# A change to a kernel

A Trainium2 kernel in raw Bass. Each change is traced through the code before it is run; then its result is given, and at the end why.

## The inputs

From the reference program:

~~~python
kernel_name = 'mk_prb_d1_jaxref_r8_8b841f'
~~~

The reference program's inputs, by name, type and shape:

~~~text
L0_attn_x: float32 [4, 1024, 128]
L0_attn_W_in: float32 [128, 128]
L0_attn_Kx: float32 [64, 1, 3]
L0_attn_Kz: float32 [64, 1, 3]
L0_attn_W_xproj: float32 [24, 64]
L0_attn_W_dt: float32 [64, 8]
L0_attn_b_dt: float32 [64]
L0_attn_A_log: float32 [64, 8]
L0_attn_D: float32 [64]
L0_attn_W_out: float32 [128, 128]
L0_ffn_w12: float32 [8, 512, 128]
L0_ffn_w3: float32 [8, 128, 256]
L0_ffn_gate_w: float32 [8, 128]
~~~

## The kernel

This version passes the check below. Parts that the changes do not touch are left out, as marked.

~~~python
from contextlib import ExitStack
import concourse.bass as bass
from concourse import mybir
ALU = mybir.AluOpType
ACT = mybir.ActivationFunctionType
AX_X = mybir.AxisListType.X
F32 = mybir.dt.float32
F32R = mybir.dt.float32r
P = 128
GROUP = 512
TILES = GROUP // P
LN_EPS = 1e-5
CLIP_MIN = 1e-4
A_MIN = 1e-4
PRE_MAX = 20.0
LOWEST = -3.0e38
GATE_STEPS = 16
RSTD_STEPS = 5
MARGIN_STEP = 8
class Stage:
    def __init__(self, sem, per, base=0):
        self.sem, self.per, self.base = sem, per, base
    def at(self, window, done):
        return window * self.per + (self.base + done)
def mixer_moe_kernel(nc, x, w_in_t, conv_taps, wx_bc_t, wx_dt, w_dt_t, b_dt, a_log, d_skip, w_out_y, w_out_yz,
                     w12_t, w3_t, gate_t, select, ident, rank_key, out):
    BATCHES, L, D = x.shape
    GROUPS = L // GROUP
    EXPERTS, H2 = w12_t.shape[1:]
    HB = H2 // 2 // P
    UNITS = EXPERTS
    HALVES = HB
    INNER = w_out_yz.shape[0] // 2
    NJ = a_log.shape[1]
    DTR = wx_dt.shape[0]
    DSTATE = wx_bc_t.shape[1] // 2
    assert D == P and 2 * INNER == P and GROUPS == 2 and HB == 2
    x_v = x.rearrange("b (g t p) d -> b g p t d", g=GROUPS, p=P)
    out_v = out.rearrange("b (g t p) d -> b g p t d", g=GROUPS, p=P)
    with ExitStack() as ctx:
        def sb(name, shape, dt=F32):
            return ctx.enter_context(nc.sbuf_tensor(name, shape, dt))
        def stage(name, per, base=0):
            return Stage(ctx.enter_context(nc.semaphore(name)), per, base)
        def event(name):
            return ctx.enter_context(nc.semaphore(name))
# ... lines 47 to 51 left out
        win_hi = sb("win_hi", [P, P], F32R)
        win_lo = sb("win_lo", [P, P], F32R)
# ... lines 54 to 79 left out
        x_sb = [sb(f"x_sb{s}", [P, TILES, D]) for s in range(2)]
        xt_hi = [sb(f"xt_hi{s}", [P, GROUP], F32R) for s in range(2)]
        xt_lo = [sb(f"xt_lo{s}", [P, GROUP], F32R) for s in range(2)]
        gates = [sb(f"gates{s}", [P, TILES, EXPERTS]) for s in range(2)]
        h_in = [sb(f"h_in{s}", [P, GROUP + 2]) for s in range(2)]
        acc = [sb(f"acc{s}", [P, TILES, D]) for s in range(2)]
        bn = sb("bn", [P, TILES, 6])
# ... lines 87 to 94 left out
        score = sb("score", [P, TILES, EXPERTS])
# ... lines 96 to 112 left out
        bc = sb("bc", [P, GROUP])
# ... lines 114 to 120 left out
        mix = sb("mix", [P, TILES, D])
        h_ps = [ctx.enter_context(nc.psum_tensor(f"h_ps{a}", [P, 2, GROUP], F32)) for a in range(2)]
        y_ps = [ctx.enter_context(nc.psum_tensor(f"y_ps{s}", [P, TILES, D], F32)) for s in range(2)]
        s_ps = [ctx.enter_context(nc.psum_tensor(f"s_ps{s}", [P, GROUP], F32)) for s in range(2)]
        small_loaded = event("small_loaded")
        late_loaded = event("late_loaded")
        w12_loaded = [event(f"w12_loaded{e}") for e in range(EXPERTS)]
        w3_loaded = event("w3_loaded")
        x_loaded = [event(f"x_loaded{s}") for s in range(2)]
        consts_set = event("consts_set")
        win_hi_done = event("win_hi_done")
        win_lo_done = event("win_lo_done")
# ... lines 133 to 137 left out
        w_comb_full = event("w_comb_full")
        wp_done = event("wp_done")
        w_out_done = event("w_out_done")
        bn_done = stage("bn_done", TILES, TILES)
        rstd_step = stage("rstd_step", RSTD_STEPS, RSTD_STEPS)
        xn_done = stage("xn_done", TILES, TILES)
        xt_full = stage("xt_full", 1, 1)
        xt_hi_done = stage("xt_hi_done", 1, 1)
        xt_lo_done = stage("xt_lo_done", 1, 1)
        score_full = stage("score_full", 1, 1)
        h_in_full = stage("h_in_full", 1, 1)
        h_in_done = stage("h_in_done", 1, 1)
        gate_stepped = stage("gate_stepped", GATE_STEPS, GATE_STEPS)
        lean_done = stage("lean_done", 1, 1)
        h_full = stage("h_full", UNITS * HALVES)
        silu_done = stage("silu_done", UNITS * HALVES)
        hid_done = stage("hid_done", UNITS * HALVES, 2)
        y_full = stage("y_full", UNITS, 2)
        gated_done = stage("gated_done", UNITS, 2)
        acc_done = stage("acc_done", UNITS + 1, 2)
# ... lines 158 to 161 left out
        bc_tanh_done = stage("bc_tanh_done", 1)
# ... lines 163 to 169 left out
        bx_done = stage("bx_done", NJ)
# ... lines 171 to 174 left out
        mix_full = stage("mix_full", 1)
        mix_done = stage("mix_done", 1, 1)
        block = ctx.enter_context(nc.Block())
        USES = ["xt", "score", "h_in", "proj"] + [f"bc{n}" for n in range(2 * NJ)] + ["mix"]
        def bank(g, use):
            return s_ps[(g * len(USES) + USES.index(use)) % 2]
        comb_ps = bank(-1, "proj")
        def flat(t):
            return t[:, :, :].rearrange("p t d -> p (t d)")
        SMALL = ((id_sb, ident), (win_f, w_in_t), (gate_f, gate_t), (key_sb, rank_key))
        LATE = ((sel_f, select), (taps, conv_taps), (wx_dt_sb, wx_dt), (w_dt_sb, w_dt_t), (b_dt_sb, b_dt),
                (a_in, a_log), (d_sb, d_skip), (wy_in, w_out_y), (wyz_in, w_out_yz), (wx_bc_sb, wx_bc_t))
        @block.sync
        def _(sp):
# ... lines 189 to 191 left out
            sp.dma_start(w12_f[:, 0, :], w12_t[:, 0, :]).then_inc(w12_loaded[0], 16)
            for dst, src in LATE:
                sp.dma_start(dst[:], src).then_inc(late_loaded, 16)
            for e in range(1, EXPERTS):
                sp.dma_start(w12_f[:, e, :], w12_t[:, e, :]).then_inc(w12_loaded[e], 16)
            sp.dma_start(x_sb[1][:, :, :], x_v[0, 1]).then_inc(x_loaded[1], 16)
            sp.dma_start(w3_sb[:, :, :, :], w3_t).then_inc(w3_loaded, 16)
            with sp.Fori(0, BATCHES) as i:
                for g in range(GROUPS):
                    w = i * GROUPS + g
                    sp.wait_ge(acc_done.sem, acc_done.at(w, 1))
                    sp.dma_start(x_sb[g][:, :, :], x_v[(i + 1) % BATCHES, g]).then_inc(x_loaded[g], 16)
                    sp.wait_ge(acc_done.sem, acc_done.at(w, UNITS + 1))
                    sp.dma_start(out_v[i, g], acc[g][:, :, :]).then_inc(out_stored[g], 16)
            for g in range(GROUPS):
                sp.wait_ge(out_stored[g], 16 * (BATCHES + 1))
                sp.wait_ge(x_loaded[g], 16 * (BATCHES + 1))
        @block.gpsimd
        def _(pool):
            for st in (hid_done, y_full, gated_done, acc_done, mix_done):
                pool.sem_inc(st.sem, st.base)
            for s in range(2):
                pool.sem_inc(out_stored[s], 16)
            nc.gpsimd.memset(wp[:, :], 0.0).then_inc(consts_set, 1)
            nc.gpsimd.memset(power[:, :], -0.5).then_inc(consts_set, 1)
            nc.gpsimd.memset(quarter[:, :], 0.25).then_inc(consts_set, 1)
            nc.gpsimd.memset(h_in[0][:, 0:1], 0.0).then_inc(consts_set, 1)
# ... lines 219 to 233 left out
                nc.gpsimd.tensor_tensor(var_eps[:, :], square_sum[:, :], gap_sq[:, :], ALU.add).then_inc(rstd_step.sem, 1)
                pool.wait_ge(rstd_step.sem, rstd_step.at(w, 4))
                nc.gpsimd.tensor_tensor(rstd[:, :], var_eps[:, :], power[:, :], ALU.pow).then_inc(rstd_step.sem, 1)
            inverse_deviation(-1)
            with pool.Fori(0, BATCHES) as i:
                for g in range(GROUPS):
                    w = i * GROUPS + g
# ... lines 241 to 248 left out
                    def sum_pair(p):
                        pool.wait_ge(c_state_done.sem, c_state_done.at(w, 2 * p + 2))
                        nc.gpsimd.tensor_tensor(bx[2 * p][:, :], bx[2 * p][:, :], bx[2 * p + 1][:, :],
                                                ALU.add).then_inc(state_sum_step.sem, 1)
                    inverse_deviation(w)
                    for u in range(UNITS):
                        add_expert(u)
                        if u == 5:
                            sum_pair(0)
                        if u == 6:
                            sum_pair(1)
                            pool.wait_ge(state_sum_step.sem, state_sum_step.at(w, 2))
                            nc.gpsimd.tensor_tensor(bx[0][:, :], bx[0][:, :], bx[2][:, :], ALU.add).then_inc(state_sum_step.sem, 1)
                    pool.wait_ge(mix_done.sem, mix_done.at(w, 1))
                    pool.wait_ge(acc_done.sem, acc_done.at(w, UNITS))
                    nc.gpsimd.tensor_tensor(flat(acc[g]), flat(acc[g]), flat(mix), ALU.add).then_inc(acc_done.sem, 1)
        @block.scalar
        def _(act):
            def keep_xt_hi(w, slot, ps):
                act.wait_ge(xt_full.sem, xt_full.at(w, 1))
                nc.scalar.copy(xt_hi[slot][:, :], ps[:, :]).then_inc(xt_hi_done.sem, 1)
            def keep_h_in(w, slot, ps, halo):
                act.wait_ge(h_in_full.sem, h_in_full.at(w, 1))
                last = nc.scalar.copy(h_in[slot][:, 1:GROUP + 1], ps[:, :])
# ... lines 273 to 276 left out
            def lean_to_best(w):
                act.wait_ge(gate_stepped.sem, gate_stepped.at(w, MARGIN_STEP + 1))
                nc.scalar.activation(lean[:, :], margin[:, :], ACT.Tanh, scale=0.5).then_inc(lean_done.sem, 1)
            keep_xt_hi(-1, 0, bank(-1, "xt"))
            act.wait_ge(small_loaded, 16 * len(SMALL))
            nc.scalar.copy(win_hi[:, :], win_f[:, :])
            nc.scalar.copy(gate_hi[:, :], gate_f[:, :]).then_inc(win_hi_done, 1)
            act.wait_ge(w12_loaded[0], 16)
            nc.scalar.copy(w12_hi[:, 0, :], w12_f[:, 0, :]).then_inc(w12_hi_done, 1)
            keep_h_in(-1, 0, bank(-1, "h_in"), False)
            act.wait_ge(late_loaded, 16 * len(LATE))
            nc.scalar.copy(sel_r[INNER:P, :, :], sel_f[INNER:P, :, :]).then_inc(sel_done, 1)
            act.wait_ge(consts_set, 1)
# ... lines 290 to 299 left out
            for e in range(1, EXPERTS):
                act.wait_ge(w12_loaded[e], 16)
                nc.scalar.copy(w12_hi[:, e, :], w12_f[:, e, :]).then_inc(w12_hi_done, 1)
            lean_to_best(-1)
            with act.Fori(0, BATCHES) as i:
                for g in range(GROUPS):
                    w = i * GROUPS + g
                    def silu(u, a):
                        act.wait_ge(h_full.sem, h_full.at(w, HALVES * u + a + 1))
                        nc.scalar.activation(g_sb[a][:, :], h_ps[a][:, 0, :], ACT.Silu).then_inc(silu_done.sem, 1)
# ... lines 310 to 314 left out
                    def bc_tanh():
                        act.wait_ge(proj_full.sem, proj_full.at(w, 1))
                        nc.scalar.activation(bc[INNER:P, :], bank(g, "proj")[INNER:P, :], ACT.Tanh).then_inc(bc_tanh_done.sem, 1)
# ... lines 318 to 326 left out
                            nc.scalar.activation(decay[j][:, :], delta[:, :], ACT.Exp, scale=a_neg[:, j:j + 1]).then_inc(decay_done.sem, 1)
                    for u in range(UNITS):
                        silu(u, 0)
                        if u == 1:
                            keep_xt_hi(w, 1 - g, bank(g, "xt"))
                        silu(u, 1)
                        if u == 1:
                            keep_h_in(w, 1 - g, bank(g, "h_in"), g == 0)
                        if u == 2:
                            conv_silu()
                        if u == 3:
                            bc_tanh()
                            nc.scalar.preload_act_table_set("natural_log_exp_and_others")
                            softplus()
                            decay_exp()
                            nc.scalar.preload_act_table_set("silu_and_others")
                        if u == 6:
                            lean_to_best(w)
        @block.vector
        def _(dve):
            def statistics(w, slot, loads):
                dve.wait_ge(x_loaded[slot], loads * 16)
                for t in range(TILES):
                    nc.vector.bn_stats(bn[:, t, :], x_sb[slot][:, t, :]).then_inc(bn_done.sem, 1)
            def normalise(w, slot):
                dve.wait_ge(rstd_step.sem, rstd_step.at(w, RSTD_STEPS))
                for t in range(TILES):
                    nc.vector.tensor_scalar(xn[:, t, :], x_sb[slot][:, t, :], mean[:, t:t + 1], rstd[:, t:t + 1],
                                            ALU.subtract, ALU.mult).then_inc(xn_done.sem, 1)
            def keep_xt_lo(w, slot, ps):
                dve.wait_ge(xt_hi_done.sem, xt_hi_done.at(w, 1))
                nc.vector.tensor_tensor(xt_lo[slot][:, :], ps[:, :], xt_hi[slot][:, :].bitcast(F32), ALU.subtract).then_inc(xt_lo_done.sem, 1)
            def wide(t):
                return t[:, :].unsqueeze(2).to_broadcast([P, TILES, EXPERTS])
            def gate_step(w, slot, ps, n):
# ... lines 362 to 390 left out
                elif n > 0 and m == 4:
                    last = nc.vector.tensor_tensor(one_hot[k][:, :, :], keyed[k][:, :, :], wide(key_max[k]), ALU.is_equal)
                last.then_inc(gate_stepped.sem, 1)
            statistics(-1, 0, 1)
            normalise(-1, 0)
            keep_xt_lo(-1, 0, bank(-1, "xt"))
            dve.wait_ge(win_hi_done, 1)
            nc.vector.tensor_tensor(win_lo[:, :], win_f[:, :], win_hi[:, :].bitcast(F32), ALU.subtract)
            nc.vector.tensor_tensor(gate_lo[:, :], gate_f[:, :], gate_hi[:, :].bitcast(F32), ALU.subtract).then_inc(win_lo_done, 1)
            dve.wait_ge(w12_hi_done, 1)
            nc.vector.tensor_tensor(w12_lo[:, 0, :], w12_f[:, 0, :], w12_hi[:, 0, :].bitcast(F32), ALU.subtract).then_inc(w12_lo_done, 1)
            gate_step(-1, 0, bank(-1, "score"), 0)
            dve.wait_ge(late_loaded, 16 * len(LATE))
            nc.vector.scalar_tensor_tensor(out=a_abs[:, :], in0=a_in[:, :], scalar=-1.0, in1=a_in[:, :],
                                           op0=ALU.mult, op1=ALU.max).then_inc(a_dve_step, 1)
# ... lines 406 to 413 left out
            for e in range(1, EXPERTS):
                dve.wait_ge(w12_hi_done, e + 1)
                nc.vector.tensor_tensor(w12_lo[:, e, :], w12_f[:, e, :], w12_hi[:, e, :].bitcast(F32), ALU.subtract).then_inc(w12_lo_done, 1)
                for n in range(2 * e - 1, 2 * e + 1):
                    gate_step(-1, 0, bank(-1, "score"), n)
            for n in range(2 * EXPERTS - 1, GATE_STEPS):
                gate_step(-1, 0, bank(-1, "score"), n)
            with dve.Fori(0, BATCHES) as i:
                for g in range(GROUPS):
                    w = i * GROUPS + g
                    def product(u, a):
                        dve.wait_ge(silu_done.sem, silu_done.at(w, HALVES * u + a + 1))
                        dve.wait_ge(y_full.sem, y_full.at(w, u - 1))
                        nc.vector.tensor_tensor(hid[u % 2][a][:, :], h_ps[a][:, 1, :], g_sb[a][:, :], ALU.mult).then_inc(hid_done.sem, 1)
                    def gate(u):
                        dve.wait_ge(y_full.sem, y_full.at(w, u + 1))
                        dve.wait_ge(acc_done.sem, acc_done.at(w, u - 1 if u > 1 else u - 2))
                        if u == 0:
                            dve.wait_ge(gate_stepped.sem, gate_stepped.at(w - 1, GATE_STEPS))
                        nc.vector.tensor_tensor(gated[u % 2][:, :, :], y_ps[u % 2][:, :, :],
                                                gates[g][:, :, u].unsqueeze(2).to_broadcast([P, TILES, D]), ALU.mult).then_inc(gated_done.sem, 1)
                    def convolve():
                        dve.wait_ge(h_in_done.sem, h_in_done.at(w, 1))
                        nc.vector.tensor_scalar(conv[:, :], h_in[g][:, 0:GROUP], taps[:, 0:1], None, ALU.mult).then_inc(conv_stepped.sem, 1)
                        for k in range(1, 3):
                            dve.wait_ge(conv_stepped.sem, conv_stepped.at(w, k))
                            nc.vector.scalar_tensor_tensor(out=conv[:, :], in0=h_in[g][:, k:k + GROUP], scalar=taps[:, k:k + 1],
                                                           in1=conv[:, :], op0=ALU.mult, op1=ALU.add).then_inc(conv_stepped.sem, 1)
                    def keep_pre():
                        dve.wait_ge(proj_full.sem, proj_full.at(w, 1))
                        nc.vector.tensor_scalar(pre[:, :], bank(g, "proj")[0:INNER, :], b_dt_sb[:, 0:1], PRE_MAX,
                                                ALU.add, ALU.min).then_inc(pre_done.sem, 1)
# ... lines 446 to 456 left out
                    def clip_delta():
                        dve.wait_ge(softplus_step.sem, softplus_step.at(w, 3))
                        nc.vector.tensor_scalar(delta[:, :], delta[:, :], CLIP_MIN, 1.0, ALU.max, ALU.min).then_inc(delta_done.sem, 1)
                    def clip_decay(j):
                        dve.wait_ge(decay_done.sem, decay_done.at(w, j + 1))
                        nc.vector.tensor_scalar(decay[j][:, :], decay[j][:, :], CLIP_MIN, 1.0, ALU.max, ALU.min).then_inc(clip_done.sem, 1)
# ... lines 463 to 467 left out
                    def scan(j):
                        dve.wait_ge(drive_done.sem, drive_done.at(w, j + 1))
                        first = 0.0 if g == 0 else state[0][j][:, GROUP - 1:GROUP]
                        nc.vector.tensor_tensor_scan(state[g][j][:, :], decay[j][:, :], bx[j][:, :], first, ALU.mult, ALU.add).then_inc(scan_done.sem, 1)
# ... lines 472 to 475 left out
                    def keep_mix():
                        dve.wait_ge(mix_full.sem, mix_full.at(w, 1))
                        nc.vector.tensor_copy(flat(mix), bank(g, "mix")[:, :]).then_inc(mix_done.sem, 1)
                    def next_gate(first, end):
                        for n in range(first, end):
                            gate_step(w, 1 - g, bank(g, "score"), n)
                    statistics(w, 1 - g, i + 1 + g)
                    for u in range(UNITS):
                        product(u, 0)
                        if u == 5:
                            negative_drive(0)
                            b_times_x(2)
                            scan(0)
                        if u == 6:
                            c_times_state(0)
                            scan(2)
                        if u == 7:
                            c_times_state(2)
                        product(u, 1)
                        if u > 0:
                            gate(u - 1)
                        if u == 0:
                            normalise(w, 1 - g)
                        if u == 1:
                            keep_xt_lo(w, 1 - g, bank(g, "xt"))
                            next_gate(0, 1)
                        if u == 2:
                            convolve()
                        if u == 3:
                            keep_pre()
                            next_gate(1, 4)
                            clip_delta()
                            split_bc()
                        if u == 4:
                            b_times_x(0)
                            clip_decay(0)
                            b_times_x(1)
                            clip_decay(1)
                            next_gate(4, 8)
                        if u == 5:
                            negative_drive(1)
                            b_times_x(3)
                            scan(1)
                            clip_decay(2)
                            clip_decay(3)
                            negative_drive(2)
                            next_gate(8, 12)
                        if u == 6:
                            c_times_state(1)
                            negative_drive(3)
                            scan(3)
                        if u == 7:
                            c_times_state(3)
                            next_gate(12, GATE_STEPS)
                            keep_mix()
                    gate(UNITS - 1)
        @block.tensor
        def _(pe):
            def transpose_xn(w, ps):
                pe.wait_ge(xn_done.sem, xn_done.at(w, TILES))
# ... lines 536 to 538 left out
            def three_pass(out_ps, left_hi, left_lo, right_hi, right_lo):
                nc.tensor.matmul(out_ps, left_lo, right_hi, start=True, stop=False)
                nc.tensor.matmul(out_ps, left_hi, right_lo, start=False, stop=False)
                return nc.tensor.matmul(out_ps, left_hi, right_hi, start=False, stop=True)
            def scores(w, slot, ps):
                pe.wait_ge(xt_lo_done.sem, xt_lo_done.at(w, 1))
                for t in range(TILES):
                    c = slice(t * P, (t + 1) * P)
                    last = three_pass(ps[:, t * EXPERTS:(t + 1) * EXPERTS], xt_hi[slot][:, c], xt_lo[slot][:, c],
                                      gate_hi[:, :], gate_lo[:, :])
                last.then_inc(score_full.sem, 1)
            def project_in(w, slot, ps):
                three_pass(ps[:, :], win_hi[:, :], win_lo[:, :], xt_hi[slot][:, :], xt_lo[slot][:, :]).then_inc(h_in_full.sem, 1)
            pe.wait_ge(small_loaded, 16 * len(SMALL))
            transpose_xn(-1, bank(-1, "xt"))
            pe.wait_ge(win_lo_done, 1)
            scores(-1, 0, bank(-1, "score"))
            project_in(-1, 0, bank(-1, "h_in"))
            pe.wait_ge(gate_stepped.sem, 1)
            pe.wait_ge(late_loaded, 16 * len(LATE))
            nc.tensor.matmul(comb_ps[0:INNER, 0:INNER], wx_dt_sb[:, :], w_dt_sb[:, :], start=True, stop=True).then_inc(w_comb_full, 1)
            pe.wait_ge(wp_done, 1)
            pe.wait_ge(h_in_done.sem, h_in_done.at(-1, 1))
            pe.wait_ge(sel_done, 1)
            pe.wait_ge(w_out_done, 3)
            with pe.Fori(0, BATCHES) as i:
                for g in range(GROUPS):
                    w = i * GROUPS + g
                    def hidden(u, a):
                        if g == 0 and a == 0:
                            pe.wait_ge(w12_lo_done, u + 1)
                        pe.wait_ge(hid_done.sem, hid_done.at(w, HALVES * u + a - 1))
                        for part in range(2):
                            c = slice((part * HALVES + a) * P, (part * HALVES + a + 1) * P)
                            last = three_pass(h_ps[a][:, part, :], w12_hi[:, u, c], w12_lo[:, u, c], xt_hi[g][:, :], xt_lo[g][:, :])
                        last.then_inc(h_full.sem, 1)
# ... lines 575 to 582 left out
                                                        start=(a == 0), stop=(a == HALVES - 1))
                        last.then_inc(y_full.sem, 1)
                    def project():
                        pe.wait_ge(xt_lo_done.sem, xt_lo_done.at(w, 1))
                        pe.wait_ge(gate_stepped.sem, gate_stepped.at(w, 1))
                        pe.wait_ge(xz_done.sem, xz_done.at(w, 1))
                        nc.tensor.matmul(bank(g, "proj")[:, :], wp[:, :], xz[0:INNER, :], start=True, stop=True).then_inc(proj_full.sem, 1)
                    def spread(n):
                        if n == 0:
                            pe.wait_ge(bc_split.sem, bc_split.at(w, 2))
                            pe.wait_ge(h_in_done.sem, h_in_done.at(w, 1))
                        elif n == 1:
                            pe.wait_ge(pre_done.sem, pre_done.at(w, 1))
                            pe.wait_ge(bc_tanh_done.sem, bc_tanh_done.at(w, 1))
                        elif n < NJ + 2:
                            pe.wait_ge(bx_done.sem, bx_done.at(w, n - 1))
                        else:
                            pe.wait_ge(c_state_done.sem, c_state_done.at(w, n - NJ - 1))
                        nc.tensor.matmul(bank(g, f"bc{n}")[:, :], sel_r[INNER:P, n, :], bc_r[INNER:P, :], start=True, stop=True).then_inc(bc_full.sem, 1)
                    def project_out():
# ... lines 603 to 605 left out
                            nc.tensor.matmul(bank(g, "mix")[:, c], bx[0][:, c], wy_neg[:, :], start=True, stop=False)
                            last = nc.tensor.matmul(bank(g, "mix")[:, c], xz[:, c], wxz[:, :], start=False, stop=True)
                        last.then_inc(mix_full.sem, 1)
                    for u in range(UNITS):
                        hidden(u, 0)
                        if u == 1:
                            transpose_xn(w, bank(g, "xt"))
                        if u == 5:
                            spread(2)
                        if u == 6:
                            spread(4)
                        if u == 7:
                            spread(6)
                        hidden(u, 1)
                        if u > 0:
                            expert_out(u - 1)
                        if u == 1:
                            pe.wait_ge(mix_done.sem, mix_done.at(w - 1, 1))
                            scores(w, 1 - g, bank(g, "score"))
                            project_in(w, 1 - g, bank(g, "h_in"))
                        if u == 3:
                            project()
                        if u == 4:
                            spread(0)
                            spread(1)
                        if u == 5:
                            spread(3)
                        if u == 6:
                            spread(5)
                        if u == 7:
                            spread(7)
                            project_out()
                    expert_out(UNITS - 1)
def kernel(**inputs):
# ... lines 640 to 650 left out
    experts, d, hidden = w3.shape
# ... lines 652 to 682 left out
    ins = {k: nc.dram_tensor(k, a.shape, mybir.dt.from_np(a.dtype), kind="ExternalInput").ap() for k, a in arrays.items()}
    out = nc.dram_tensor("out", arrays["x"].shape, F32, kind="ExternalOutput").ap()
# ... lines 685 to 688 left out
~~~

## The check

Each version is built for the chip and then run in the instruction-level simulator with its race detector on. The run must end, and the outputs must be finite and agree with the reference within bounds. A version can fail by a data race, a semaphore race, a deadlock, NaN or inf, wrong values, a read of memory that it has not written, or a refusal by the build. The simulator fills memory that was never written with NaN and refuses most reads of bytes that still belong to an earlier tile.

## Change 1, to the kernel above

~~~diff
--- before.py
+++ after.py
@@ -80,6 +80,8 @@
         x_sb = [sb(f"x_sb{s}", [P, TILES, D]) for s in range(2)]
         xt_hi = [sb(f"xt_hi{s}", [P, GROUP], F32R) for s in range(2)]
         xt_lo = [sb(f"xt_lo{s}", [P, GROUP], F32R) for s in range(2)]
+        new_hi = sb("new_hi", [P, GROUP], F32R)
+        new_lo = sb("new_lo", [P, GROUP], F32R)
         gates = [sb(f"gates{s}", [P, TILES, EXPERTS]) for s in range(2)]
         h_in = [sb(f"h_in{s}", [P, GROUP + 2]) for s in range(2)]
         acc = [sb(f"acc{s}", [P, TILES, D]) for s in range(2)]
@@ -126,6 +128,7 @@
         late_loaded = event("late_loaded")
         w12_loaded = [event(f"w12_loaded{e}") for e in range(EXPERTS)]
         w3_loaded = event("w3_loaded")
+        xt_moved = [event(f"xt_moved{s}") for s in range(2)]
         x_loaded = [event(f"x_loaded{s}") for s in range(2)]
         consts_set = event("consts_set")
         win_hi_done = event("win_hi_done")
@@ -138,18 +141,18 @@
         w_comb_full = event("w_comb_full")
         wp_done = event("wp_done")
         w_out_done = event("w_out_done")
-        bn_done = stage("bn_done", TILES, TILES)
-        rstd_step = stage("rstd_step", RSTD_STEPS, RSTD_STEPS)
-        xn_done = stage("xn_done", TILES, TILES)
-        xt_full = stage("xt_full", 1, 1)
-        xt_hi_done = stage("xt_hi_done", 1, 1)
-        xt_lo_done = stage("xt_lo_done", 1, 1)
-        score_full = stage("score_full", 1, 1)
-        h_in_full = stage("h_in_full", 1, 1)
-        h_in_done = stage("h_in_done", 1, 1)
-        gate_stepped = stage("gate_stepped", GATE_STEPS, GATE_STEPS)
-        lean_done = stage("lean_done", 1, 1)
-        h_full = stage("h_full", UNITS * HALVES)
+        bn_done = stage("bn_done", TILES, 2 * TILES)
+        rstd_step = stage("rstd_step", RSTD_STEPS, 2 * RSTD_STEPS)
+        xn_done = stage("xn_done", TILES, 2 * TILES)
+        xt_full = stage("xt_full", 1, 2)
+        xt_hi_done = stage("xt_hi_done", 1, 2)
+        xt_lo_done = stage("xt_lo_done", 1, 2)
+        score_full = stage("score_full", 1, 2)
+        h_in_full = stage("h_in_full", 1, 2)
+        h_in_done = stage("h_in_done", 1, 2)
+        gate_stepped = stage("gate_stepped", GATE_STEPS, 2 * GATE_STEPS)
+        lean_done = stage("lean_done", 1, 2)
+        h_full = stage("h_full", UNITS * HALVES, 2)
         silu_done = stage("silu_done", UNITS * HALVES)
         hid_done = stage("hid_done", UNITS * HALVES, 2)
         y_full = stage("y_full", UNITS, 2)
@@ -175,10 +178,15 @@
         mix_full = stage("mix_full", 1)
         mix_done = stage("mix_done", 1, 1)
         block = ctx.enter_context(nc.Block())
-        USES = ["xt", "score", "h_in", "proj"] + [f"bc{n}" for n in range(2 * NJ)] + ["mix"]
+        USES = (["proj"] + [f"bc{n}" for n in range(NJ)] + ["xt", "score", "h_in"]
+                + [f"bc{n}" for n in range(NJ, 2 * NJ)] + ["mix"])
+        FIRST_USES = ["xt-2", "score-2", "h_in-2", "xt-1", "score-1", "h_in-1", "comb"]
+        assert len(USES) % 2 == 1 and len(FIRST_USES) % 2 == 1
         def bank(g, use):
             return s_ps[(g * len(USES) + USES.index(use)) % 2]
-        comb_ps = bank(-1, "proj")
+        def first_bank(use):
+            return s_ps[FIRST_USES.index(use) % 2]
+        comb_ps = first_bank("comb")
         def flat(t):
             return t[:, :, :].rearrange("p t d -> p (t d)")
         SMALL = ((id_sb, ident), (win_f, w_in_t), (gate_f, gate_t), (key_sb, rank_key))
@@ -192,13 +200,17 @@
             sp.dma_start(w12_f[:, 0, :], w12_t[:, 0, :]).then_inc(w12_loaded[0], 16)
             for dst, src in LATE:
                 sp.dma_start(dst[:], src).then_inc(late_loaded, 16)
+            sp.dma_start(x_sb[1][:, :, :], x_v[0, 1]).then_inc(x_loaded[1], 16)
             for e in range(1, EXPERTS):
                 sp.dma_start(w12_f[:, e, :], w12_t[:, e, :]).then_inc(w12_loaded[e], 16)
-            sp.dma_start(x_sb[1][:, :, :], x_v[0, 1]).then_inc(x_loaded[1], 16)
             sp.dma_start(w3_sb[:, :, :, :], w3_t).then_inc(w3_loaded, 16)
             with sp.Fori(0, BATCHES) as i:
                 for g in range(GROUPS):
                     w = i * GROUPS + g
+                    sp.wait_ge(xt_lo_done.sem, xt_lo_done.at(w - 1, 1))
+                    sp.wait_ge(h_full.sem, h_full.at(w, 0))
+                    sp.dma_start(xt_hi[1 - g][:, :].bitcast(F32), new_hi[:, :].bitcast(F32)).then_inc(xt_moved[1 - g], 16)
+                    sp.dma_start(xt_lo[1 - g][:, :].bitcast(F32), new_lo[:, :].bitcast(F32)).then_inc(xt_moved[1 - g], 16)
                     sp.wait_ge(acc_done.sem, acc_done.at(w, 1))
                     sp.dma_start(x_sb[g][:, :, :], x_v[(i + 1) % BATCHES, g]).then_inc(x_loaded[g], 16)
                     sp.wait_ge(acc_done.sem, acc_done.at(w, UNITS + 1))
@@ -206,12 +218,14 @@
             for g in range(GROUPS):
                 sp.wait_ge(out_stored[g], 16 * (BATCHES + 1))
                 sp.wait_ge(x_loaded[g], 16 * (BATCHES + 1))
+            sp.wait_ge(xt_moved[0], 32 * (BATCHES + 1))
         @block.gpsimd
         def _(pool):
-            for st in (hid_done, y_full, gated_done, acc_done, mix_done):
+            for st in (h_full, hid_done, y_full, gated_done, acc_done, mix_done):
                 pool.sem_inc(st.sem, st.base)
             for s in range(2):
                 pool.sem_inc(out_stored[s], 16)
+            pool.sem_inc(xt_moved[0], 32)
             nc.gpsimd.memset(wp[:, :], 0.0).then_inc(consts_set, 1)
             nc.gpsimd.memset(power[:, :], -0.5).then_inc(consts_set, 1)
             nc.gpsimd.memset(quarter[:, :], 0.25).then_inc(consts_set, 1)
@@ -234,6 +248,7 @@
                 nc.gpsimd.tensor_tensor(var_eps[:, :], square_sum[:, :], gap_sq[:, :], ALU.add).then_inc(rstd_step.sem, 1)
                 pool.wait_ge(rstd_step.sem, rstd_step.at(w, 4))
                 nc.gpsimd.tensor_tensor(rstd[:, :], var_eps[:, :], power[:, :], ALU.pow).then_inc(rstd_step.sem, 1)
+            inverse_deviation(-2)
             inverse_deviation(-1)
             with pool.Fori(0, BATCHES) as i:
                 for g in range(GROUPS):
@@ -250,23 +265,23 @@
                         pool.wait_ge(c_state_done.sem, c_state_done.at(w, 2 * p + 2))
                         nc.gpsimd.tensor_tensor(bx[2 * p][:, :], bx[2 * p][:, :], bx[2 * p + 1][:, :],
                                                 ALU.add).then_inc(state_sum_step.sem, 1)
-                    inverse_deviation(w)
                     for u in range(UNITS):
-                        add_expert(u)
-                        if u == 5:
+                        if u == 3:
+                            inverse_deviation(w)
+                        if u == 6:
                             sum_pair(0)
-                        if u == 6:
                             sum_pair(1)
                             pool.wait_ge(state_sum_step.sem, state_sum_step.at(w, 2))
                             nc.gpsimd.tensor_tensor(bx[0][:, :], bx[0][:, :], bx[2][:, :], ALU.add).then_inc(state_sum_step.sem, 1)
+                        add_expert(u)
                     pool.wait_ge(mix_done.sem, mix_done.at(w, 1))
                     pool.wait_ge(acc_done.sem, acc_done.at(w, UNITS))
                     nc.gpsimd.tensor_tensor(flat(acc[g]), flat(acc[g]), flat(mix), ALU.add).then_inc(acc_done.sem, 1)
         @block.scalar
         def _(act):
-            def keep_xt_hi(w, slot, ps):
+            def keep_xt_hi(w, hi, ps):
                 act.wait_ge(xt_full.sem, xt_full.at(w, 1))
-                nc.scalar.copy(xt_hi[slot][:, :], ps[:, :]).then_inc(xt_hi_done.sem, 1)
+                nc.scalar.copy(hi[:, :], ps[:, :]).then_inc(xt_hi_done.sem, 1)
             def keep_h_in(w, slot, ps, halo):
                 act.wait_ge(h_in_full.sem, h_in_full.at(w, 1))
                 last = nc.scalar.copy(h_in[slot][:, 1:GROUP + 1], ps[:, :])
@@ -277,13 +292,15 @@
             def lean_to_best(w):
                 act.wait_ge(gate_stepped.sem, gate_stepped.at(w, MARGIN_STEP + 1))
                 nc.scalar.activation(lean[:, :], margin[:, :], ACT.Tanh, scale=0.5).then_inc(lean_done.sem, 1)
-            keep_xt_hi(-1, 0, bank(-1, "xt"))
+            keep_xt_hi(-2, xt_hi[0], first_bank("xt-2"))
             act.wait_ge(small_loaded, 16 * len(SMALL))
             nc.scalar.copy(win_hi[:, :], win_f[:, :])
             nc.scalar.copy(gate_hi[:, :], gate_f[:, :]).then_inc(win_hi_done, 1)
             act.wait_ge(w12_loaded[0], 16)
             nc.scalar.copy(w12_hi[:, 0, :], w12_f[:, 0, :]).then_inc(w12_hi_done, 1)
-            keep_h_in(-1, 0, bank(-1, "h_in"), False)
+            keep_h_in(-2, 0, first_bank("h_in-2"), False)
+            keep_xt_hi(-1, new_hi, first_bank("xt-1"))
+            keep_h_in(-1, 1, first_bank("h_in-1"), True)
             act.wait_ge(late_loaded, 16 * len(LATE))
             nc.scalar.copy(sel_r[INNER:P, :, :], sel_f[INNER:P, :, :]).then_inc(sel_done, 1)
             act.wait_ge(consts_set, 1)
@@ -300,6 +317,7 @@
             for e in range(1, EXPERTS):
                 act.wait_ge(w12_loaded[e], 16)
                 nc.scalar.copy(w12_hi[:, e, :], w12_f[:, e, :]).then_inc(w12_hi_done, 1)
+            lean_to_best(-2)
             lean_to_best(-1)
             with act.Fori(0, BATCHES) as i:
                 for g in range(GROUPS):
@@ -327,20 +345,22 @@
                             nc.scalar.activation(decay[j][:, :], delta[:, :], ACT.Exp, scale=a_neg[:, j:j + 1]).then_inc(decay_done.sem, 1)
                     for u in range(UNITS):
                         silu(u, 0)
-                        if u == 1:
-                            keep_xt_hi(w, 1 - g, bank(g, "xt"))
+                        if u == 0:
+                            conv_silu()
                         silu(u, 1)
                         if u == 1:
-                            keep_h_in(w, 1 - g, bank(g, "h_in"), g == 0)
+                            bc_tanh()
                         if u == 2:
-                            conv_silu()
-                        if u == 3:
-                            bc_tanh()
                             nc.scalar.preload_act_table_set("natural_log_exp_and_others")
                             softplus()
                             decay_exp()
                             nc.scalar.preload_act_table_set("silu_and_others")
-                        if u == 6:
+                        if u == 4:
+                            act.wait_ge(xt_moved[1 - g], 32 * (i + 1 + g))
+                            keep_xt_hi(w, new_hi, bank(g, "xt"))
+                        if u == 5:
+                            keep_h_in(w, g, bank(g, "h_in"), g == 1)
+                        if u == 7:
                             lean_to_best(w)
         @block.vector
         def _(dve):
@@ -353,9 +373,9 @@
                 for t in range(TILES):
                     nc.vector.tensor_scalar(xn[:, t, :], x_sb[slot][:, t, :], mean[:, t:t + 1], rstd[:, t:t + 1],
                                             ALU.subtract, ALU.mult).then_inc(xn_done.sem, 1)
-            def keep_xt_lo(w, slot, ps):
+            def keep_xt_lo(w, hi, lo, ps):
                 dve.wait_ge(xt_hi_done.sem, xt_hi_done.at(w, 1))
-                nc.vector.tensor_tensor(xt_lo[slot][:, :], ps[:, :], xt_hi[slot][:, :].bitcast(F32), ALU.subtract).then_inc(xt_lo_done.sem, 1)
+                nc.vector.tensor_tensor(lo[:, :], ps[:, :], hi[:, :].bitcast(F32), ALU.subtract).then_inc(xt_lo_done.sem, 1)
             def wide(t):
                 return t[:, :].unsqueeze(2).to_broadcast([P, TILES, EXPERTS])
             def gate_step(w, slot, ps, n):
@@ -391,15 +411,18 @@
                 elif n > 0 and m == 4:
                     last = nc.vector.tensor_tensor(one_hot[k][:, :, :], keyed[k][:, :, :], wide(key_max[k]), ALU.is_equal)
                 last.then_inc(gate_stepped.sem, 1)
-            statistics(-1, 0, 1)
-            normalise(-1, 0)
-            keep_xt_lo(-1, 0, bank(-1, "xt"))
+            statistics(-2, 0, 1)
+            normalise(-2, 0)
+            keep_xt_lo(-2, xt_hi[0], xt_lo[0], first_bank("xt-2"))
             dve.wait_ge(win_hi_done, 1)
             nc.vector.tensor_tensor(win_lo[:, :], win_f[:, :], win_hi[:, :].bitcast(F32), ALU.subtract)
             nc.vector.tensor_tensor(gate_lo[:, :], gate_f[:, :], gate_hi[:, :].bitcast(F32), ALU.subtract).then_inc(win_lo_done, 1)
             dve.wait_ge(w12_hi_done, 1)
             nc.vector.tensor_tensor(w12_lo[:, 0, :], w12_f[:, 0, :], w12_hi[:, 0, :].bitcast(F32), ALU.subtract).then_inc(w12_lo_done, 1)
-            gate_step(-1, 0, bank(-1, "score"), 0)
+            statistics(-1, 1, 1)
+            normalise(-1, 1)
+            gate_step(-2, 0, first_bank("score-2"), 0)
+            keep_xt_lo(-1, new_hi, new_lo, first_bank("xt-1"))
             dve.wait_ge(late_loaded, 16 * len(LATE))
             nc.vector.scalar_tensor_tensor(out=a_abs[:, :], in0=a_in[:, :], scalar=-1.0, in1=a_in[:, :],
                                            op0=ALU.mult, op1=ALU.max).then_inc(a_dve_step, 1)
@@ -415,9 +438,10 @@
                 dve.wait_ge(w12_hi_done, e + 1)
                 nc.vector.tensor_tensor(w12_lo[:, e, :], w12_f[:, e, :], w12_hi[:, e, :].bitcast(F32), ALU.subtract).then_inc(w12_lo_done, 1)
                 for n in range(2 * e - 1, 2 * e + 1):
-                    gate_step(-1, 0, bank(-1, "score"), n)
-            for n in range(2 * EXPERTS - 1, GATE_STEPS):
-                gate_step(-1, 0, bank(-1, "score"), n)
+                    gate_step(-2, 0, None, n)
+            gate_step(-2, 0, None, 15)
+            for n in range(GATE_STEPS):
+                gate_step(-1, 1, first_bank("score-1"), n)
             with dve.Fori(0, BATCHES) as i:
                 for g in range(GROUPS):
                     w = i * GROUPS + g
@@ -429,11 +453,11 @@
                         dve.wait_ge(y_full.sem, y_full.at(w, u + 1))
                         dve.wait_ge(acc_done.sem, acc_done.at(w, u - 1 if u > 1 else u - 2))
                         if u == 0:
-                            dve.wait_ge(gate_stepped.sem, gate_stepped.at(w - 1, GATE_STEPS))
+                            dve.wait_ge(gate_stepped.sem, gate_stepped.at(w - 2, GATE_STEPS))
                         nc.vector.tensor_tensor(gated[u % 2][:, :, :], y_ps[u % 2][:, :, :],
                                                 gates[g][:, :, u].unsqueeze(2).to_broadcast([P, TILES, D]), ALU.mult).then_inc(gated_done.sem, 1)
                     def convolve():
-                        dve.wait_ge(h_in_done.sem, h_in_done.at(w, 1))
+                        dve.wait_ge(h_in_done.sem, h_in_done.at(w - 1, 1))
                         nc.vector.tensor_scalar(conv[:, :], h_in[g][:, 0:GROUP], taps[:, 0:1], None, ALU.mult).then_inc(conv_stepped.sem, 1)
                         for k in range(1, 3):
                             dve.wait_ge(conv_stepped.sem, conv_stepped.at(w, k))
@@ -476,59 +500,53 @@
                     def keep_mix():
                         dve.wait_ge(mix_full.sem, mix_full.at(w, 1))
                         nc.vector.tensor_copy(flat(mix), bank(g, "mix")[:, :]).then_inc(mix_done.sem, 1)
-                    def next_gate(first, end):
+                    def new_gate(first, end):
                         for n in range(first, end):
-                            gate_step(w, 1 - g, bank(g, "score"), n)
-                    statistics(w, 1 - g, i + 1 + g)
+                            gate_step(w, g, bank(g, "score"), n)
+                    convolve()
                     for u in range(UNITS):
                         product(u, 0)
-                        if u == 5:
-                            negative_drive(0)
+                        if u == 3:
                             b_times_x(2)
-                            scan(0)
-                        if u == 6:
-                            c_times_state(0)
-                            scan(2)
-                        if u == 7:
-                            c_times_state(2)
+                            b_times_x(3)
                         product(u, 1)
                         if u > 0:
                             gate(u - 1)
-                        if u == 0:
-                            normalise(w, 1 - g)
                         if u == 1:
-                            keep_xt_lo(w, 1 - g, bank(g, "xt"))
-                            next_gate(0, 1)
+                            keep_pre()
+                            split_bc()
                         if u == 2:
-                            convolve()
+                            clip_delta()
+                            b_times_x(0)
+                            b_times_x(1)
+                            statistics(w, g, i + 2)
                         if u == 3:
-                            keep_pre()
-                            next_gate(1, 4)
-                            clip_delta()
-                            split_bc()
+                            for j in range(NJ):
+                                clip_decay(j)
+                            normalise(w, g)
                         if u == 4:
-                            b_times_x(0)
-                            clip_decay(0)
-                            b_times_x(1)
-                            clip_decay(1)
-                            next_gate(4, 8)
+                            negative_drive(0)
+                            negative_drive(1)
+                            keep_xt_lo(w, new_hi, new_lo, bank(g, "xt"))
+                            scan(0)
                         if u == 5:
-                            negative_drive(1)
-                            b_times_x(3)
                             scan(1)
-                            clip_decay(2)
-                            clip_decay(3)
                             negative_drive(2)
-                            next_gate(8, 12)
+                            negative_drive(3)
+                            new_gate(0, 1)
+                            scan(2)
+                            scan(3)
+                            c_times_state(0)
                         if u == 6:
                             c_times_state(1)
-                            negative_drive(3)
-                            scan(3)
+                            c_times_state(2)
+                            c_times_state(3)
+                            new_gate(1, 8)
                         if u == 7:
-                            c_times_state(3)
-                            next_gate(12, GATE_STEPS)
+                            new_gate(8, 14)
                             keep_mix()
                     gate(UNITS - 1)
+                    new_gate(14, GATE_STEPS)
         @block.tensor
         def _(pe):
             def transpose_xn(w, ps):
@@ -540,22 +558,27 @@
                 nc.tensor.matmul(out_ps, left_lo, right_hi, start=True, stop=False)
                 nc.tensor.matmul(out_ps, left_hi, right_lo, start=False, stop=False)
                 return nc.tensor.matmul(out_ps, left_hi, right_hi, start=False, stop=True)
-            def scores(w, slot, ps):
+            def scores(w, hi, lo, ps):
                 pe.wait_ge(xt_lo_done.sem, xt_lo_done.at(w, 1))
                 for t in range(TILES):
                     c = slice(t * P, (t + 1) * P)
-                    last = three_pass(ps[:, t * EXPERTS:(t + 1) * EXPERTS], xt_hi[slot][:, c], xt_lo[slot][:, c],
+                    last = three_pass(ps[:, t * EXPERTS:(t + 1) * EXPERTS], hi[:, c], lo[:, c],
                                       gate_hi[:, :], gate_lo[:, :])
                 last.then_inc(score_full.sem, 1)
-            def project_in(w, slot, ps):
-                three_pass(ps[:, :], win_hi[:, :], win_lo[:, :], xt_hi[slot][:, :], xt_lo[slot][:, :]).then_inc(h_in_full.sem, 1)
+            def project_in(w, hi, lo, ps):
+                three_pass(ps[:, :], win_hi[:, :], win_lo[:, :], hi[:, :], lo[:, :]).then_inc(h_in_full.sem, 1)
             pe.wait_ge(small_loaded, 16 * len(SMALL))
-            transpose_xn(-1, bank(-1, "xt"))
+            transpose_xn(-2, first_bank("xt-2"))
             pe.wait_ge(win_lo_done, 1)
-            scores(-1, 0, bank(-1, "score"))
-            project_in(-1, 0, bank(-1, "h_in"))
-            pe.wait_ge(gate_stepped.sem, 1)
+            scores(-2, xt_hi[0], xt_lo[0], first_bank("score-2"))
+            project_in(-2, xt_hi[0], xt_lo[0], first_bank("h_in-2"))
+            pe.wait_ge(gate_stepped.sem, gate_stepped.at(-2, 1))
+            transpose_xn(-1, first_bank("xt-1"))
+            pe.wait_ge(h_in_done.sem, h_in_done.at(-2, 1))
+            scores(-1, new_hi, new_lo, first_bank("score-1"))
+            project_in(-1, new_hi, new_lo, first_bank("h_in-1"))
             pe.wait_ge(late_loaded, 16 * len(LATE))
+            pe.wait_ge(gate_stepped.sem, gate_stepped.at(-1, 1))
             nc.tensor.matmul(comb_ps[0:INNER, 0:INNER], wx_dt_sb[:, :], w_dt_sb[:, :], start=True, stop=True).then_inc(w_comb_full, 1)
             pe.wait_ge(wp_done, 1)
             pe.wait_ge(h_in_done.sem, h_in_done.at(-1, 1))
@@ -567,6 +590,8 @@
                     def hidden(u, a):
                         if g == 0 and a == 0:
                             pe.wait_ge(w12_lo_done, u + 1)
+                        if u == 0 and a == 0:
+                            pe.wait_ge(xt_moved[g], 32 * i + 32)
                         pe.wait_ge(hid_done.sem, hid_done.at(w, HALVES * u + a - 1))
                         for part in range(2):
                             c = slice((part * HALVES + a) * P, (part * HALVES + a + 1) * P)
@@ -583,19 +608,20 @@
                                                         start=(a == 0), stop=(a == HALVES - 1))
                         last.then_inc(y_full.sem, 1)
                     def project():
-                        pe.wait_ge(xt_lo_done.sem, xt_lo_done.at(w, 1))
-                        pe.wait_ge(gate_stepped.sem, gate_stepped.at(w, 1))
                         pe.wait_ge(xz_done.sem, xz_done.at(w, 1))
                         nc.tensor.matmul(bank(g, "proj")[:, :], wp[:, :], xz[0:INNER, :], start=True, stop=True).then_inc(proj_full.sem, 1)
                     def spread(n):
                         if n == 0:
                             pe.wait_ge(bc_split.sem, bc_split.at(w, 2))
-                            pe.wait_ge(h_in_done.sem, h_in_done.at(w, 1))
+                            pe.wait_ge(mix_done.sem, mix_done.at(w - 1, 1))
                         elif n == 1:
                             pe.wait_ge(pre_done.sem, pre_done.at(w, 1))
-                            pe.wait_ge(bc_tanh_done.sem, bc_tanh_done.at(w, 1))
-                        elif n < NJ + 2:
+                        elif n < NJ:
                             pe.wait_ge(bx_done.sem, bx_done.at(w, n - 1))
+                        elif n == NJ:
+                            pe.wait_ge(gate_stepped.sem, gate_stepped.at(w, 1))
+                        elif n == NJ + 1:
+                            pe.wait_ge(h_in_done.sem, h_in_done.at(w, 1))
                         else:
                             pe.wait_ge(c_state_done.sem, c_state_done.at(w, n - NJ - 1))
                         nc.tensor.matmul(bank(g, f"bc{n}")[:, :], sel_r[INNER:P, n, :], bc_r[INNER:P, :], start=True, stop=True).then_inc(bc_full.sem, 1)
@@ -607,33 +633,34 @@
                             last = nc.tensor.matmul(bank(g, "mix")[:, c], xz[:, c], wxz[:, :], start=False, stop=True)
                         last.then_inc(mix_full.sem, 1)
                     for u in range(UNITS):
+                        if u == 4:
+                            pe.wait_ge(bx_done.sem, bx_done.at(w, NJ - 1))
+                            transpose_xn(w, bank(g, "xt"))
+                        if u == 5:
+                            pe.wait_ge(bx_done.sem, bx_done.at(w, NJ))
+                            scores(w, new_hi, new_lo, bank(g, "score"))
+                            project_in(w, new_hi, new_lo, bank(g, "h_in"))
                         hidden(u, 0)
                         if u == 1:
-                            transpose_xn(w, bank(g, "xt"))
-                        if u == 5:
+                            project()
+                        if u == 2:
                             spread(2)
                         if u == 6:
-                            spread(4)
-                        if u == 7:
-                            spread(6)
+                            spread(NJ + 2)
                         hidden(u, 1)
+                        if u == 2:
+                            spread(3)
+                        if u == 6:
+                            spread(NJ + 3)
                         if u > 0:
                             expert_out(u - 1)
                         if u == 1:
-                            pe.wait_ge(mix_done.sem, mix_done.at(w - 1, 1))
-                            scores(w, 1 - g, bank(g, "score"))
-                            project_in(w, 1 - g, bank(g, "h_in"))
-                        if u == 3:
-                            project()
-                        if u == 4:
                             spread(0)
                             spread(1)
                         if u == 5:
-                            spread(3)
-                        if u == 6:
-                            spread(5)
+                            spread(NJ)
+                            spread(NJ + 1)
                         if u == 7:
-                            spread(7)
                             project_out()
                     expert_out(UNITS - 1)
 def kernel(**inputs):
~~~

### Trace

1. The diff, hunk by hunk:
 - SBUF: `new_hi`, `new_lo`, each [128, 512] F32R, 2 KiB a partition.
 - Semaphores: `xt_moved[0..1]`.
 - Stage bases: bn_done to lean_done gain a second prologue window; `h_full` gets base 2.
 - Banks: `USES` reordered, `FIRST_USES` and `first_bank` added, `comb_ps` now taken from `first_bank`.
 - SP: the `x_sb[1]` load comes earlier; two SBUF-to-SBUF moves per window into `xt_hi/xt_lo[1 - g]`; a final wait on `xt_moved[0]`.
 - Pool: pre-increments of `h_full` and `xt_moved[0]`; `inverse_deviation(-2)`; new places for `inverse_deviation(w)` and `sum_pair`.
 - ACT: a second prologue window, and a new order in the loop.
 - DVE: a second prologue window, with `gate_step(-1, 1, ...)` after all 16 steps of window -2; the loop is reordered and `gates[g]` is rewritten in window w.
 - PE: a second prologue window; a new wait `gate_stepped.at(-1, 1)` before the `comb_ps` matmul; loop order and waits of `spread` changed.

2. Stage arithmetic. `at(w, d) = w*per + base + d`. For `gate_stepped`, per 16 and base 32: `at(-2, 1)` = 1, `at(-1, 1)` = 17, `at(0, 1)` = 33. Pool pre-increments only h_full, hid_done, y_full, gated_done, acc_done and mix_done (plus `out_stored` and `xt_moved[0]`), so `gate_stepped` starts at 0 and 17 needs seventeen real DVE gate steps. The DVE prologue gives one for window -2 at n=0, then n=1..14 for e=1..7, then n=15, which is 16. The seventeenth is `gate_step(-1, 1, first_bank("score-1"), 0)`.

3. Can the wait `h_full.at(0, 0)` = 2 on SP be met by PE increments instead of Pool's? PE's first `hidden` waits `hid_done.at(0, -1)` = 1, which Pool raises after `h_full` in its tuple. Pool's 2 therefore comes first: closed by `for st in (h_full, hid_done, ...)`.

4. `xt_moved`. w=0 puts 32 on slot 1, and PE at w=1 waits 32. w=1 raises slot 0 from Pool's 32 to 64, and PE at w=2 (i=1) waits 64. Both DMAs of a pair are always counted in full; the Trainium skill's DMA page warns that two DMAs in flight on one semaphore can fill a smaller count between them. Could a later pair mix in? SP at w=3 waits `h_full.at(3, 0)`, which needs w=2's hidden matmuls, issued behind PE's wait for 64. ACT at w=0 waits `xt_moved[1]` ≥ 32 before overwriting `new_hi`; at w=1 it waits `xt_moved[0]` ≥ 64. `new_lo` follows through `xt_hi_done`.

5. `FIRST_USES` banks: xt-2 in 0, score-2 in 1, h_in-2 in 0, xt-1 in 1, score-1 in 0, h_in-1 in 1, comb in 0. project_in(-2) overwrites bank 0 after `xt_lo_done.at(-2, 1)`. transpose(-1) takes bank 1 after gate step 1. scores(-1) takes bank 0 after `h_in_done.at(-2, 1)`. The comb matmul overwrites score-1's bank, so it waits for the seventeenth step. The banks are consistent; the cost is that new wait.

6. Who reads `comb_ps`, and where does that stand against the seventeenth step? PE's order is:
 `pe.wait_ge(gate_stepped.sem, gate_stepped.at(-1, 1))`, then the comb matmul `.then_inc(w_comb_full, 1)`, then `pe.wait_ge(wp_done, 1)`.
 The copy of comb into `wp` is in omitted text. The Trainium skill's PSUM page leaves only ScalarE and VectorE able to read PSUM, so Pool's omitted lines cannot hold it. It must precede the main loop's dependence on PE, since PE waits `wp_done` before its own Fori and all loop work needs PE's `hidden`. That leaves two omitted stretches of straight prologue: ACT 290-299, which follow `act.wait_ge(consts_set, 1)` (the first `consts_set` increment is the memset of `wp`), or DVE 406-413. The other omitted ACT and DVE stretches are helper bodies or loop code.

7. Case ACT 290-299. ACT waits for `w_comb_full` there, and only afterwards runs
 `for e in range(1, EXPERTS): ... nc.scalar.copy(w12_hi[:, e, :], ...).then_inc(w12_hi_done, 1)`.
 Until then `w12_hi_done` is 1. DVE in its loop at e=1 executes `dve.wait_ge(w12_hi_done, 2)` before step n=1 of window -2. So `gate_stepped` stays at 1, while PE needs 17 before it issues the comb matmul. The cycle is ACT → `w_comb_full` → PE → `gate_stepped` 17 → DVE → `w12_hi_done` 2 → ACT.

8. Case DVE 406-413. DVE waits `w_comb_full` before its e loop, having made one gate step. PE needs the seventeenth, which lies later on DVE's own queue. The cycle has two members and closes even sooner.

9. Could something else raise the count? `gate_stepped` is incremented only by `last.then_inc(gate_stepped.sem, 1)` at the end of `gate_step`, and every prologue call that makes steps 2 to 17 lies behind those points. In the old code PE waited `gate_stepped.sem` for 1, made before `late_loaded`, so the same chain ran freely. Could the comb reader omit its wait? Then `comb_ps` would be read unordered in the passing version, and the race check would have refused that. Both places end the same way.

10. Remaining places, briefly. Prologue `statistics(-1, 1, 1)` needs `x_loaded[1]` 16, now issued before the w12 loads for e=1..7. `bn` is rewritten after `normalise(-2)`, which waited the fifth rstd step. `gate_step(-2, 0, None, n)` for n>0 rests on omitted lines, though the old `project` released the score bank after one step. In the loop, `new_gate(14, GATE_STEPS)` comes after `gate(7)` has read `gates[g]`; which steps write `gates` is left out. `statistics(w, g, i + 2)` matches the SP load made after `acc_done.at(w, 1)`, with value 16*(i+2). None of the loop work is reached: PE stands in front of its Fori.

11. Forecast. Setup arrives with ordered accesses, then PE stands at the wait for 17, the comb reader at `w_comb_full`, and the remaining engine behind it. This holds on every schedule, since it depends on queue order alone. The only unseen fact is which of two places reads comb, and either closes the cycle. Doubts over the `gates` rewrite rank below it. The expected end is a hang.

Verdict before the run: it deadlocks (chance of passing: 4 in 100).

### Result

The version deadlocked.

~~~text
DeadlockException: Deadlock detected!
simulate(): machine quiescent with 33 timeline(s) still parked — deadlock:
  core 0 I-1529: parked on SemWait { wait: SyncWait { sync_type: semaphore, id: 135, ant_name: Some("gate_stepped"), wait_mode: sem_ge_imm, wait_value: Some(17), wait_reg: None }, receive_overhead_ns: 29 }
  core 0 I-2227: parked on SemWait { wait: SyncWait { sync_type: semaphore, id: 142, ant_name: Some("acc_done"), wait_mode: sem_ge_reg, wait_value: None, wait_reg: Some("SP_tmp_96") }, receive_overhead_ns: 0 }
  core 0 I-2234: parked on SemWait { wait: SyncWait { sync_type: semaphore, id: 141, ant_name: Some("gated_done"), wait_mode: sem_ge_reg, wait_value: None, wait_reg: Some("Pool_tmp_207") }, receive_overhead_ns: 8 }
  core 0 I-450: parked on SemWait { wait: SyncWait { sync_type: semaphore, id: 123, ant_name: Some("w_comb_full"), wait_mode: sem_ge_imm, wait_value: Some(1), wait_reg: None }, receive_overhead_ns: 8 }
[cut]
~~~

## Trying a fix

Steps 5 to 9 found it: I-1529 is PE's wait for `gate_stepped` 17, I-450 the comb reader at `w_comb_full` 1. Comb needs a bank freed without gate steps. Window order also loops: `spread(2)` precedes `hidden(2, 1)`; `spread(3)` and `spread(NJ + 3)` precede the `expert_out` that DVE's counts need.

~~~diff
--- before.py
+++ after.py
@@ -181,5 +181,5 @@
         USES = (["proj"] + [f"bc{n}" for n in range(NJ)] + ["xt", "score", "h_in"]
                 + [f"bc{n}" for n in range(NJ, 2 * NJ)] + ["mix"])
-        FIRST_USES = ["xt-2", "score-2", "h_in-2", "xt-1", "score-1", "h_in-1", "comb"]
+        FIRST_USES = ["xt-2", "score-2", "h_in-2", "xt-1", "h_in-1", "score-1", "comb"]
         assert len(USES) % 2 == 1 and len(FIRST_USES) % 2 == 1
         def bank(g, use):
@@ -579,8 +579,8 @@
             project_in(-1, new_hi, new_lo, first_bank("h_in-1"))
             pe.wait_ge(late_loaded, 16 * len(LATE))
-            pe.wait_ge(gate_stepped.sem, gate_stepped.at(-1, 1))
+            pe.wait_ge(h_in_done.sem, h_in_done.at(-1, 1))
             nc.tensor.matmul(comb_ps[0:INNER, 0:INNER], wx_dt_sb[:, :], w_dt_sb[:, :], start=True, stop=True).then_inc(w_comb_full, 1)
             pe.wait_ge(wp_done, 1)
-            pe.wait_ge(h_in_done.sem, h_in_done.at(-1, 1))
+            pe.wait_ge(gate_stepped.sem, gate_stepped.at(-1, 1))
             pe.wait_ge(sel_done, 1)
             pe.wait_ge(w_out_done, 3)
@@ -644,15 +644,14 @@
                         if u == 1:
                             project()
-                        if u == 2:
-                            spread(2)
                         if u == 6:
                             spread(NJ + 2)
                         hidden(u, 1)
+                        if u > 0:
+                            expert_out(u - 1)
                         if u == 2:
+                            spread(2)
                             spread(3)
                         if u == 6:
                             spread(NJ + 3)
-                        if u > 0:
-                            expert_out(u - 1)
                         if u == 1:
                             spread(0)
~~~

Comb follows h_in-1 in bank 0, whose ACT copy precedes both possible comb readers. Score-1 moves to bank 1, after `xt_lo_done` frees xt-1; the wait for 17, now after `wp_done`, guards its first reuse in the loop. The moved `spread` calls follow the `hidden` and `expert_out` that DVE needs before `b_times_x` and `c_times_state`, and keep their order. No space is added. The left-out step that writes `gates[g]` remains the main risk of a race. Chance of passing: 72 in 100.

The patched version passed the check.

The run confirms the two new places around comb; the patched version was not run on a chip. The patch cures the fault, giving up `spread(2)` between the halves of `hidden`. The loop hunk was not run alone: its cycles rest on a guess that the left-out `b_times_x` and `c_times_state` raise the awaited counts. "Comb needs a bank freed without gate steps" is stricter than the need: PE still waits for gate step 1 on its way to comb, and that is harmless, since DVE makes the step ahead of `late_loaded`. Only steps that lie behind the comb reader close the cycle.

## Why change 1 failed

The rule comes from the code: each queue runs in order, and the waits formed a cycle. Before the change PE waited only for the first gate step, which DVE made before any possible place of the comb reader.

The same rule likely governs the loop as change 1 ordered it, though no run reached that order on PE. `spread(2)` waits `bx_done.at(w, 1)`, and `b_times_x(0)` stands behind `product(2, 1)`, which needs a later PE matmul. A chip would hang too, since the prologue cycle lies in the program's own semaphores (not run).

The trace in hindsight. Steps 6 to 8 decided it: the wait before the comb matmul, against a comb reader that sits ahead of the seventeenth step.

Two sentences prove false. Step 6 says that all loop work needs PE's `hidden`, but at w=0 SP's two moves need only `xt_lo_done` and the count that Pool puts on `h_full`, and DVE's first `convolve()` waits only for `h_in_done.at(-1, 1)` and its own `conv_stepped` counts. Step 10 says that none of the loop work is reached. The message shows waits on `acc_done` and `gated_done` against registers of SP and Pool, which are loop waits. SP's first loop waits, `xt_lo_done` at 2 and `h_full` at 2, are met before PE's loop, so its two moves for w=0 were issued before it parked. Neither sentence touches the verdict. Recounted: 17 = -16 + 32 + 1; window -2 gives 1 + 14 + 1 = 16 steps; comb, seventh in `FIRST_USES`, falls in bank 0 with score-1.

Steps 6 to 9 rested on left-out lines for the place of the comb reader; the printed message does not name its engine. Step 10 left open which gate steps write `gates`. The patched version keeps DVE's order there and passed with the race detector on, so that doubt did not turn into a fault. The trace did not compare PE's new `spread` places with DVE's order in the loop, where a second cycle likely stood behind the first.

To carry over. When a wait is added ahead of the work that makes a result, such as a wait that frees a shared PSUM bank for a scratch matmul, follow the awaited increment back along its own queue, and through each wait that stands ahead of it into the other queues, and check that nothing on that path needs the result. Do the same for each wait that a reordered loop moves ahead of other work on its queue.
